# A change to a kernel

A Trainium2 kernel in raw Bass. Each change is traced through the code before it is run; then its result is given, and at the end why.

## The inputs

From the reference program:

~~~python
kernel_name = 'mk_decoder_preln_d2_seqx_r4_246d3b'
~~~

The reference program's inputs, by name, type and shape:

~~~text
x: float32 [4, 1024, 256]
ctx_1024: float32 [4, 77, 256]
fside_BxS2_0: float32 [4, 77]
mask_BxS2_bk0: bool [4, 77]
mask_BxS2_ff1: float32 [4, 77]
L0_attn_Wq: float32 [256, 256]
L0_attn_bq: float32 [256]
L0_attn_Wk: float32 [256, 256]
L0_attn_bk: float32 [256]
L0_attn_Wv: float32 [256, 256]
L0_attn_bv: float32 [256]
L0_attn_Wo: float32 [256, 256]
L0_attn_bo: float32 [256]
L0_attn_rel_W: float32 [3, 512]
L0_attn_rel_b: float32 [3]
L0_attn_logical_bias: float32 [16, 3]
L0_attn_gate_W: float32 [16, 256]
L0_attn_gate_b: float32 [16]
L0_xattn_Wq_w: float32 [256, 256]
L0_xattn_Wq_b: float32 [256]
L0_xattn_Wkv_w: float32 [512, 256]
L0_xattn_Wkv_b: float32 [512]
L0_xattn_out_w: float32 [256, 256]
L0_xattn_out_b: float32 [256]
L0_ffn_w_gate: float32 [1024, 256]
L0_ffn_w_up: float32 [1024, 256]
L0_ffn_w_down: float32 [256, 1024]
L1_attn_Wq: float32 [256, 1024]
L1_attn_Wk: float32 [256, 1024]
L1_attn_Wv: float32 [256, 1024]
L1_attn_Wb: float32 [256, 8]
L1_attn_Wa: float32 [256, 8]
L1_attn_A_log: float32 [8]
L1_attn_dt_bias: float32 [8]
L1_attn_Wg: float32 [256, 1024]
L1_attn_o_norm_w: float32 [128]
L1_attn_Wo: float32 [1024, 256]
L1_attn_W_fc: float32 [256, 1024]
L1_attn_W_proj: float32 [1024, 256]
L1_xattn_wq: float32 [256, 256]
L1_xattn_wk: float32 [256, 256]
L1_xattn_wv: float32 [256, 256]
L1_xattn_ln_gamma: float32 [256]
L1_xattn_ln_beta: float32 [256]
L1_xattn_dense_w: float32 [256, 256]
L1_xattn_dense_b: float32 [256]
L1_ffn_Wq: float32 [256, 256]
L1_ffn_Wk_c: float32 [256, 64]
L1_ffn_Wv_c: float32 [256, 64]
L1_ffn_Wk: float32 [64, 256]
L1_ffn_Wv: float32 [64, 256]
L1_ffn_Wo: float32 [256, 256]
L1_ffn_W_shared_in: float32 [256, 1024]
L1_ffn_W_shared_out: float32 [512, 256]
L1_ffn_W1_shared: float32 [256, 1024]
L1_ffn_W2_experts: float32 [8, 512, 256]
L1_ffn_Wg_gate: float32 [256, 2]
L1_ffn_We_gate: float32 [256, 8]
L1_ffn_group_bias: float32 [2]
L1_ffn_expert_bias: float32 [8]
L1_ffn_norm1_w: float32 [256]
L1_ffn_norm2_w: float32 [256]
~~~

## The kernel

This version passes the check below. Parts that the changes do not touch are left out, as marked.

~~~python
import numpy as np
from contextlib import ExitStack
import concourse.bass as bass
from concourse import mybir
F32 = mybir.dt.float32
BF16 = mybir.dt.bfloat16
ALU = mybir.AluOpType
ACT = mybir.ActivationFunctionType
AX = mybir.AxisListType
P = 128
B, S, D = 4, 1024, 256
T = B * S
TILES = T // P
TPB = S // P
KD = D // P
NH = 16
# ... lines 17 to 21 left out
    def __init__(self, eng, sem, per, turn=None):
        self.eng, self.sem, self.per, self.turn, self.n = eng, sem, per, turn, 0
# ... lines 24 to 36 left out
class Room:
# ... lines 38 to 41 left out
    def sb(self, name, shape, dt=F32):
        return self.ctx.enter_context(self.nc.sbuf_tensor(f"{self.stage}_{name}", shape, dt))
    def ps(self, name, shape, dt=F32):
        return self.ctx.enter_context(self.nc.psum_tensor(f"{self.stage}_{name}", shape, dt))
    def sem(self, name):
        self.sems.append(self.nc.alloc_semaphore(f"{self.stage}_{name}"))
        return self.sems[-1]
# ... lines 49 to 54 left out
def stage_pre0(nc, d):
    G = 4
# ... lines 57 to 60 left out
    NA = 4 + 3 * NH
    PAIRS = ((1, 0), (2, 0), (2, 1), (0, 1))
    with ExitStack() as ctx:
# ... lines 64 to 81 left out
        row = r.sb("row", [P, 4, D + NH + NA])
# ... lines 83 to 92 left out
        def need(eng, name, value):
            if value > 0:
                eng.wait_ge(m[name], value)
# ... lines 96 to 210 left out
            dve.tensor_scalar(bqs[:], bq[:], HD ** -0.5, None, ALU.mult).then_inc(m["consts"], 1)
# ... lines 212 to 220 left out
            dve.sem_inc(m["consts"], 1)
# ... lines 222 to 330 left out
def stage_attn0(nc, d):
# ... lines 332 to 341 left out
    with ExitStack() as ctx:
# ... lines 343 to 358 left out
        row = r.sb("row", [P, 2, D])
# ... lines 360 to 378 left out
        def need(eng, name, value):
            if not isinstance(value, int) or value > 0:
                eng.wait_ge(m[name], value)
# ... lines 382 to 486 left out
                link = Link(dve, m["chain"], 1, tile(v, z))
# ... lines 488 to 619 left out
def stage_mid0(nc, d):
# ... lines 621 to 624 left out
    with ExitStack() as ctx:
# ... lines 626 to 657 left out
        e = {n: [r.sem(f"{n}{z}") for z in range(4)] for n in ("in", "out")}
        block = ctx.enter_context(nc.Block())
        def need(eng, name, value):
            if value > 0:
                eng.wait_ge(m[name], value)
# ... lines 663 to 666 left out
        def _(sp):
# ... lines 668 to 702 left out
            for z in range(4):
                sp.wait_ge(e["out"][z], 16 * TILES // 4)
# ... lines 705 to 740 left out
        def _(dve):
# ... lines 742 to 746 left out
            dve.tensor_scalar(mskf[:], mskf[:], 1.0, 1e30, ALU.subtract, ALU.mult).then_inc(m["msk"], 1)
# ... lines 748 to 764 left out
            for tile in steps():
# ... lines 766 to 772 left out
                if t is not None:
                    dve.wait_ge(m["fb_done"], 2 * t + 2)
                    need(dve, "sub_done", t - 1)
                    dve.reduce_max(mx[:, t % 2], pr[:, t % 4], AX.X).then_inc(m["mx_done"], 1)
                t = tile(1)
                if t is not None:
                    dve.wait_ge(m["exp_done"], t + 1)
                    need(dve, "pr_done", t - 1)
                    dve.reduce_sum(sm[:, t % 2], pr[:, t % 4], AX.X).then_inc(m["sum_done"], 1)
# ... lines 782 to 805 left out
                if t is not None:
# ... lines 807 to 809 left out
                    dve.tensor_tensor(pr[:, t % 4, 0:12].rearrange("p (g h) k -> p g h k", g=2),
                                      sc[:, 0:2, 0:6 * SK].rearrange("p g (h k) -> p g h k", k=SK),
                                      bias.rearrange("p (o q) k -> p o q k", o=1).to_broadcast([P, 2, 6, SK]), ALU.add).then_inc(m["fb_done"], 1)
# ... lines 813 to 947 left out
def stage_ffn0(nc, d):
# ... lines 949 to 951 left out
    LAST = TILES + 6
    with ExitStack() as ctx:
# ... lines 954 to 972 left out
        m = {n: r.sem(n) for n in names.split()}
        e = {n: [r.sem(f"{n}{k}") for k in range(10 if n == "in" else 4)] for n in ("in", "out")}
# ... lines 975 to 977 left out
        def need(eng, name, value):
            if value > 0:
                eng.wait_ge(m[name], value)
# ... lines 981 to 984 left out
        def _(sp):
# ... lines 986 to 1003 left out
            for z in range(4):
                sp.wait_ge(e["out"][z], 16 * TILES // 4)
        @block.gpsimd
        def _(pool):
# ... lines 1008 to 1010 left out
            pool.memset(half[:], -0.5).then_inc(m["consts"], 1)
            pool.wait_ge(m["consts"], 1)
# ... lines 1013 to 1045 left out
        def _(dve):
            dve.wait_ge(m["consts"], 1)
# ... lines 1048 to 1062 left out
            for s, tile in steps():
                t = tile(4)
                if t is not None:
                    dve.wait_ge(m["h_done"], t + 1)
                    need(dve, "sh_done", t - 3)
                    dve.tensor_reduce(am[:, t % 4, 1:2], hh[:, t % 2], AX.X, ALU.max, apply_absolute_value=True).then_inc(m["hm_done"], 1)
# ... lines 1069 to 1079 left out
                if t is not None:
                    dve.wait_ge(m["xn_done"], t + 1)
                    need(dve, "sx_done", t - 3)
                    dve.tensor_reduce(am[:, t % 4, 0:1], xn[:, t % 2], AX.X, ALU.max, apply_absolute_value=True).then_inc(m["xm_done"], 1)
                    scales(t, 0, "xm_done", "xi_done", "xs_done")
                t = tile(3)
                if t is not None:
                    dve.wait_ge(m["sx_done"], t + 1)
                    dve.wait_ge(m["u_mm"], t + 1)
# ... lines 1089 to 1101 left out
        def _(act):
# ... lines 1103 to 1108 left out
            act.wait_ge(m["consts"], 1)
# ... lines 1110 to 1140 left out
        def _(pe):
            wg, wu = [two(wt[n][:]) for n in range(2)]
            wd = wt[2][:].rearrange("p (c n) -> p c n", c=KI)
            pe.wait_ge(m["consts"], 1)
# ... lines 1145 to 1148 left out
            for s, tile in steps():
                t = tile(3)
                if t is not None:
# ... lines 1152 to 1162 left out
                    ins.then_inc(m["u_mm"], 1)
# ... lines 1164 to 1190 left out
def stage_gdn_in(nc, d):
    NC = 3 * GD // 512
    with ExitStack() as ctx:
# ... lines 1194 to 1210 left out
        alr, gar, zero = r.sb("alr", [P, 2, P]), r.sb("gar", [P, 2, P]), r.sb("zero", [P, P])
# ... lines 1212 to 1216 left out
        m = {n: r.sem(n) for n in names.split()}
        steps = "in free va rstd sq va2 rstd2 xn xt_mm xt_c ab_mm ab_done qk_sq nq rq qkv_done out"
        e = {n: [r.sem(f"{n}{z}") for z in range(2)] for n in steps.split()}
        block = ctx.enter_context(nc.Block())
        PAIRS = TILES // 2
# ... lines 1222 to 1232 left out
        def _(sp):
            def load(p):
                for z in range(2):
                    hold(sp, r.passed, e["free"][z], p + 1)
                    sp.dma_start(x[:, z], d["x3"][bass.ds((p * 2 + z) * P, P), :]).then_inc(e["in"][z], 16)
# ... lines 1238 to 1244 left out
            for p, last in pairs(sp):
                if not last:
                    load(p + 1)
                for z in range(2):
# ... lines 1249 to 1251 left out
                    sp.dma_start(d["qkv"][bass.ds((p * 2 + z) * P, P), :], qkv[:, z]).then_inc(e["out"][z], 16)
# ... lines 1253 to 1259 left out
            for z in range(2):
                sp.wait_ge(e["out"][z], 16 * PAIRS)
        @block.gpsimd
        def _(pool):
            pool.memset(half[:], -0.5).then_inc(m["consts"], 1)
            pool.memset(zero[:], 0.0).then_inc(m["zeros"], 1)
            pool.wait_ge(m["consts"], 1)
# ... lines 1267 to 1281 left out
        def _(dve):
# ... lines 1283 to 1337 left out
            for p, last in pairs(dve):
# ... lines 1339 to 1341 left out
                for z in range(2):
                    dve.wait_ge(e["ab_mm"][z], p + 1)
                    dve.tensor_copy(ab[:, bass.ds(p * 2 + z, 1)].rearrange("p o c -> p (o c)"), pab[z][:]).then_inc(e["ab_done"][z], 1)
                    if last and z:
                        dve.wait_ge(e["ab_done"][0], PAIRS)
                        dve.wait_ge(e["ab_done"][1], PAIRS)
# ... lines 1348 to 1364 left out
            dve.wait_ge(m["zeros"], 1)
            for n in range(2):
                dve.tensor_tensor_scan(gar[:, n], alr[:, n], zero[:], 1.0, ALU.mult, ALU.add).then_inc(m["gar_done"], 1)
# ... lines 1368 to 1453 left out
def stage_gdn_core(nc, d):
    HG = 4
    NG = GH // HG
# ... lines 1457 to 1460 left out
    with ExitStack() as ctx:
# ... lines 1462 to 1474 left out
        tm, um, xm, x5 = [r.sb(n, [P, GH, W32]) for n in ("tm", "um", "xm", "x5")]
# ... lines 1476 to 1478 left out
        st, sd = r.sb("S", [P, GH, DK]), r.sb("Sd", [P, GH, DK])
# ... lines 1480 to 1486 left out
        m = {n: r.sem(n) for n in names.split()}
# ... lines 1488 to 1492 left out
        def need(eng, name, value):
            if not isinstance(value, int) or value > 0:
                eng.wait_ge(m[name], value)
# ... lines 1496 to 1560 left out
        def _(pool):
# ... lines 1562 to 1569 left out
            pool.memset(t64[:], 0.0).then_inc(m["consts"], 1)
# ... lines 1571 to 1622 left out
        def _(act):
# ... lines 1624 to 1626 left out
            for c, q, a, x in steps(act):
# ... lines 1628 to 1668 left out
                if c is not None:
                    output(1)
                    act.wait_ge(m["o_c"], c * NG + 2 * NG)
                    act.dma_start(d["o"][bass.ds(c * P, P), :], o[:, x % 2].rearrange("p h e -> p (h e)")).then_inc(m[f"out{x % 2}"], 16)
# ... lines 1673 to 1678 left out
            for z in range(2):
                act.wait_ge(m[f"out{z}"], 16 + 16 * TILES // 2)
        @block.vector
        def _(dve):
            dve.memset(st[:], 0.0).then_inc(m["s_done"], NG)
            for c, q, a, x in steps(dve):
                if x == -1:
                    dve.wait_ge(m["w_in"], 32)
                def residual(g):
# ... lines 1688 to 1690 left out
                    dve.tensor_tensor(rr[:, gs(g)], vv[:, x % 2, gs(g)], pk[g][:], ALU.subtract).then_inc(m["r_done"], 1)
# ... lines 1692 to 1771 left out
        def _(pe):
# ... lines 1773 to 1775 left out
            for c, q, a, x in steps(pe):
                if x == -1:
                    pe.wait_ge(m["consts"], 1)
# ... lines 1779 to 1872 left out
                def results(g):
                    need(pe, "dl_done", c * NG + g + 1)
                    for h in range(g * HG, g * HG + HG):
                        ins = pe.matmul(po[g][:, h % HG], att[:, 1 + x % 4, h], dl[:, h], start=False, stop=h % HG == HG - 1)
                    ins.then_inc(m["o_mm"], 1)
                    if x == TPB - 1:
                        pe.sem_inc(m["ds_done"], 1)
                        return
                    if g == 0:
                        need(pe, "kp_done", c + 1)
                    for h in range(g * HG, g * HG + HG):
                        ins = pe.matmul(pk[g][:, h % HG], kp[:, x % 4, h], dl[:, h], start=True, stop=True)
                    ins.then_inc(m["ds_done"], 1)
# ... lines 1886 to 1940 left out
def stage_gdn_out(nc, d):
    FF = 1024
    KF = FF // P
    PAIRS = TILES // 2
    with ExitStack() as ctx:
# ... lines 1946 to 1958 left out
        no, ro = r.sb("no", [P, 2, GH]), r.sb("ro", [P, 2, GH])
# ... lines 1960 to 1970 left out
        m = {n: r.sem(n) for n in names.split()}
        e = {n: [r.sem(f"{n}{k}") for k in range(3 if n == "x_in" else 2)] for n in ("x_in", "o_in", "out")}
        block = ctx.enter_context(nc.Block())
        both = lambda v: v.rearrange("p z n -> p (z n)")
        def need(eng, name, value):
            if value > 0:
                eng.wait_ge(m[name], value)
# ... lines 1978 to 1990 left out
        def _(sp):
# ... lines 1992 to 2022 left out
            for n in range(2):
                sp.wait_ge(e["out"][n], 16 * PAIRS // 2)
        @block.gpsimd
        def _(pool):
            pool.memset(eps[:, 0], 1e-5)
            pool.memset(eps[:, 1], 1e-6)
            pool.memset(half[:], -0.5).then_inc(m["consts"], 1)
            pool.wait_ge(m["consts"], 1)
            for pair in rounds():
# ... lines 2032 to 2054 left out
                if p is not None:
                    pool.wait_ge(m["nv_done"], p + 1)
                    need(pool, "on_done", 2 * p)
                    pool.tensor_tensor(both(ro[:]), both(no[:]), half[:], ALU.pow).then_inc(m["ro_done"], 1)
        @block.vector
        def _(dve):
            dve.wait_ge(m["consts"], 1)
            for pair in rounds():
# ... lines 2063 to 2117 left out
                if p is not None:
                    need(dve, "ro_done", p)
                    for z in range(2):
                        dve.wait_ge(m["sq_done"], 2 * p + z + 1)
                        dve.reduce_sum(no[:, z], sq[:, z].rearrange("p (h e) -> p h e", e=DK), AX.X).then_inc(m["no_done"], 1)
# ... lines 2123 to 2190 left out
        def _(pe):
# ... lines 2192 to 2228 left out
            def project(p, z):
# ... lines 2230 to 2232 left out
                pe.wait_ge(m["xm_done"], 2 * min(p + 1, PAIRS - 1) + z + 1)
# ... lines 2234 to 2274 left out
def stage_lin(nc, d):
    SK = 77
    NKV = D + NH
    TURN = 13
    LAST = TILES + TURN + 4
    with ExitStack() as ctx:
# ... lines 2281 to 2286 left out
        same = r.sb("same", [P, KD, NKV])
# ... lines 2288 to 2304 left out
        py = [r.ps(f"py{n}", [P, 512]) for n in range(2)]
# ... lines 2306 to 2308 left out
        m = {n: r.sem(n) for n in names.split()}
        e = {n: [r.sem(f"{n}{k}") for k in range(6 if n == "xr_in" else 4)] for n in ("x_in", "a_in", "xr_in", "att_out", "z_out", "src_out")}
        block = ctx.enter_context(nc.Block())
        def need(eng, name, value):
            if value > 0:
                eng.wait_ge(m[name], value)
# ... lines 2315 to 2320 left out
        def _(sp):
# ... lines 2322 to 2340 left out
            for s, tile in steps():
# ... lines 2342 to 2345 left out
                if j is not None:
# ... lines 2347 to 2350 left out
                    sp.dma_start(a[:, j % 4], rows[j * P:(j + 1) * P, :]).then_inc(e["a_in"][j % 4], 16)
# ... lines 2352 to 2360 left out
                if j is not None:
                    sp.wait_ge(m["z_done"], j + 1)
                    sp.dma_start(d["x5"][j * P:(j + 1) * P, :], z_[:, j % 4]).then_inc(e["z_out"][j % 4], 16)
# ... lines 2364 to 2367 left out
            for n in range(4):
                sp.wait_ge(e["z_out"][n], 16 * TILES // 4)
                sp.wait_ge(e["src_out"][n], 16 * TILES // 4)
        @block.gpsimd
        def _(pool):
# ... lines 2373 to 2378 left out
            pool.memset(half[:], -0.5).then_inc(m["consts"], 1)
            pool.wait_ge(m["consts"], 1)
# ... lines 2381 to 2409 left out
        def _(dve):
            dve.wait_ge(m["consts"], 1)
# ... lines 2412 to 2565 left out
        def _(pe):
# ... lines 2567 to 2594 left out
            pe.wait_ge(m["consts"], 1)
            for s, tile in steps():
# ... lines 2597 to 2626 left out
                if j is not None:
                    pe.wait_ge(e["a_in"][j % 4], 16 * (j // 4) + 16)
# ... lines 2629 to 2641 left out
def stage_pre1(nc, d):
    G = 4
# ... lines 2644 to 2648 left out
    with ExitStack() as ctx:
# ... lines 2650 to 2662 left out
        row = r.sb("row", [P, 2, G, D])
# ... lines 2664 to 2669 left out
        m = {n: r.sem(n) for n in names.split()}
        block = ctx.enter_context(nc.Block())
        def need(eng, name, value):
            if value > 0:
                eng.wait_ge(m[name], value)
# ... lines 2675 to 2723 left out
        def _(dve):
# ... lines 2725 to 2732 left out
            def rest(k):
# ... lines 2734 to 2736 left out
                dve.tensor_tensor(qr[:, k % 4], qf[:, k % 4], parts[:, k % 4, 0], ALU.subtract).then_inc(m["qr_done"], 1)
            def last(k):
                dve.wait_ge(m["p1_done"], k + 1)
                dve.wait_ge(m["qr_done"], k + 1)
                dve.tensor_tensor(parts[:, k % 4, 2], qr[:, k % 4], parts[:, k % 4, 1], ALU.subtract).then_inc(m["p2_done"], 1)
# ... lines 2742 to 2750 left out
        def _(act):
# ... lines 2752 to 2762 left out
            def row_copy(i, s):
# ... lines 2764 to 2766 left out
                act.activation(row[:, i % 2, s], rowp[:], ACT.Copy).then_inc(m["row_done"], 1)
# ... lines 2768 to 2843 left out
def stage_attn1(nc, d):
# ... lines 2845 to 2847 left out
    QT = W // P
    GC = GR * HD
# ... lines 2850 to 2855 left out
    with ExitStack() as ctx:
# ... lines 2857 to 2869 left out
        row = r.sb("row", [P, 2, QT, GC])
# ... lines 2871 to 2875 left out
        m = {n: r.sem(n) for n in names.split()}
# ... lines 2877 to 2929 left out
        def _(sp):
            def load_v(v, w):
                sp.dma_start(vs[:], d["v1"][bass.ds((v * 2 + w // 2) * S, S), :].rearrange("(n p) c -> p n c", p=P)).then_inc(m["vs_in"], 16)
            def negated_maxima(v, w):
                it = v * BODY + w
                pause(sp, "nt_done", it + 1)
                sp.dma_start(d["mx1"][bass.ds(it * 3, 3)].rearrange("a s i -> s a i"), nt[:]).then_inc(m["nt_out"], 16)
# ... lines 2937 to 2939 left out
            def store(v, w):
# ... lines 2941 to 2943 left out
                sp.dma_start(d["at1"][bass.ds(u * S + (w % 2) * W, W), :].rearrange("(t p) c -> p t c", p=P),
                             row[:, w % 2]).then_inc(m[f"out{w % 2}"], 16)
# ... lines 2946 to 2969 left out
        def _(pool):
# ... lines 2971 to 2977 left out
            def split(it):
# ... lines 2979 to 2982 left out
                pool.tensor_tensor(nr[:], nf[:], nt[:, 0], ALU.subtract).then_inc(m["nr_done"], 1)
# ... lines 2984 to 2986 left out
                pool.tensor_tensor(nt[:, 2], nr[:], nt[:, 1], ALU.subtract).then_inc(m["nt_done"], 1)
# ... lines 2988 to 2998 left out
        def _(dve):
            def row_maxima(v, w, n):
                for j in range(4 * n, 4 * n + 4):
                    number = (v * BODY + w) * 4 * NB + j
                    pause(dve, "max_mm", number + 1)
                    dve.reduce_max(mx[w % 2][:].rearrange("p h t a -> p (h t a)")[:, j:j + 1], bank(("row", number))[:], AX.X).then_inc(m["max_done"], 1)
            def negate(v, w):
                pause(dve, "max_done", (v * BODY + w + 1) * 4 * NB)
                dve.tensor_reduce(nm[:].rearrange("p (h t) -> p h t", h=GR), mx[w % 2][:], AX.X, ALU.max, negate=True).then_inc(m["nm_done"], 1)
# ... lines 3008 to 3011 left out
            def normalise(v, w):
# ... lines 3013 to 3016 left out
                dve.reciprocal(rs[:], o[:, :, :, HD:HD + 1]).then_inc(m["chain"], 1)
                pause(dve, "chain", it + 1)
                pause(dve, f"out{w % 2}", (v * 2 + w // 2) * 16)
                dve.tensor_tensor(row[:, w % 2].rearrange("p t (h e) -> p t h e", e=HD), o[:, :, :, 0:HD],
                                  rs[:].to_broadcast([P, QT, GR, HD]), ALU.mult).then_inc(m["row_done"], 1)
# ... lines 3022 to 3128 left out
def stage_moe(nc, d):
    HID = 512
    KH = HID // P
    NG, NE = 2, 8
    NL = NG + NE
    TOPK = 2
    BIG = 1e30
    ROUND = 12582912.0
    PAIRS = TILES // 2
    HALF = PAIRS // 2
    HT = TILES // 2
    ZERO_ROWS = NE * REGION
    SL = SLOTS
    with ExitStack() as ctx:
# ... lines 3143 to 3152 left out
        off, slot_no, slot_row = r.sb("off", [P, 2, 2, NE]), r.sb("slot_no", [P, SL]), r.sb("slot_row", [P, 2, SL])
        half = r.sb("half", [P, 2])
        zero = r.sb("zero", [P, HID])
# ... lines 3156 to 3158 left out
        acc = r.sb("acc", [P, TILES, D])
        junk = r.sb("junk", [P, 2, D])
        ssq, va, rs = [r.sb(n, [P, 2, 2]) for n in ("ssq", "va", "rs")]
        ssq2, va2, rs2 = [r.sb(n, [P, 2, 2]) for n in ("ssq2", "va2", "rs2")]
        sil, hidt, hid = r.sb("sil", [P, 2, HID]), r.sb("hidt", [P, 2, KH, 2 * P]), r.sb("hid", [P, 4, HID])
        lg, gm, em, dif, ex = r.sb("lg", [P, 2, NL]), r.sb("gm", [P, 2, 1]), r.sb("em", [P, 2, 1]), r.sb("dif", [P, 2, NL]), r.sb("ex", [P, 2, NL])
        ing, sm, pe_ = r.sb("ing", [P, 2, NE]), r.sb("sm", [P, 2, 2]), r.sb("pe", [P, 2, NE])
# ... lines 3166 to 3182 stand in the diff
        few = r.ps("few", [P, 64])
# ... lines 3184 to 3193 stand in the diff
        def need(eng, name, value):
            if value > 0:
                eng.wait_ge(m[name], value)
        def steps():
            yield None, 0
            for i in range(PAIRS):
                yield i, i + 1 if i + 1 < PAIRS else None
        def tail(s):
            n = s - SL - 4
            c, k = n // 4, n % 4
            return (c, k) if 0 <= c < HALF else None
        @block.sync
        def _(sp):
            def load_pair(p):
# ... lines 3208 to 3211 left out
                for z in range(2):
                    sp.dma_start(a[:, p % 2, z].rearrange("p (h c) -> p h c", h=4), d["at1"].rearrange("(u s) c -> u s c", s=S)
                                 [b * 4:b * 4 + 4, (ih * 2 + z) * P:(ih * 2 + z + 1) * P, :].rearrange("h p c -> p h c")).then_inc(e["a_in"][p % 2], 16)
                    sp.dma_start(src[:, p % 2, z], d["src1"][(p * 2 + z) * P:(p * 2 + z + 1) * P, :]).then_inc(e["a_in"][p % 2], 16)
            def pad(h):
                sp.wait_ge(m["table_done"], h + 1)
# ... lines 3218 to 3238 stand in the diff
            sp.dma_start(ident[:], d["ident"]).then_inc(m["id_in"], 16)
            load_pair(0)
            sp.dma_start(wo[:], rows_in(d["L1_ffn_Wo"])).then_inc(m["wo_in"], 16)
            sp.dma_start(n1[:], d["L1_ffn_norm1_w"].partition_broadcast(P)).then_inc(m["n1_in"], 16)
# ... lines 3243 to 3249 left out
            sp.dma_start(wso[:], rows_in(d["L1_ffn_W_shared_out"])).then_inc(m["wso_in"], 16)
            sp.dma_start(earlier[:], d["before"].partition_broadcast(P)).then_inc(m["const_in"], 16)
            sp.dma_start(upto[:], d["moe_upto"].partition_broadcast(P)).then_inc(m["const_in"], 16)
            sp.dma_start(upper[:], d["moe_upper"]).then_inc(m["const_in"], 16)
# ... lines 3254 to 3262 stand in the diff
            for i, nxt in steps():
                if nxt is not None and nxt + 1 < PAIRS and nxt >= 1:
                    load_pair(nxt + 1)
                if i == HALF + 1:
                    pad(0)
            for s in range(3):
                load_rows(s)
            for s in range(LAST):
                if s == 2:
# ... lines 3272 to 3284 stand in the diff
        def _(pool):
            pool.memset(ones[:], 1.0)
            pool.memset(zero[:], 0.0)
            pool.memset(half[:], -0.5).then_inc(m["consts"], 1)
            pool.wait_ge(m["consts"], 1)
# ... lines 3290 to 3293 left out
            def scatter(p):
                pool.wait_ge(m["pos_done"], p + 1)
                for z in range(2):
                    t = 2 * p + z
                    pool.wait_ge(m["mul_done"], 4 * p + 3 + z)
# ... lines 3299 to 3311 stand in the diff
                pool.tensor_tensor(rs2[:, c % 2], va2[:, c % 2], half[:], ALU.pow).then_inc(m["rs2_done"], 1)
            for i, nxt in steps():
                if nxt is not None:
# ... lines 3315 to 3329 stand in the diff
            wide = lambda v, n: v.to_broadcast([P, 2, n])
            flat = lambda v: v.rearrange("p z n -> p (z n)")
            def product(n):
                i, q = n // 4, n % 4
                dve.wait_ge(m["sil_done"], n + 1)
                if q < 2:
                    need(dve, "so_mm", i - 1)
                    out = hidt[:, i % 2, 2 * q:2 * q + 2].rearrange("p c n -> p (c n)")
                else:
                    t = 2 * i + q - 2
                    if t >= 4:
                        dve.wait_ge(e["sc_out"][t % 4], 32 * (t // 4))
                    out = hid[:, t % 4]
                dve.tensor_tensor(out, sil[:, n % 2], ub[n % 2][:], ALU.mult).then_inc(m["mul_done"], 1)
            def first_sum(p):
                dve.wait_ge(e["a_in"][p % 2], 64 * (p // 2) + 64)
# ... lines 3346 to 3360 left out
            def logits_in(p):
# ... lines 3362 to 3374 left out
                dve.tensor_tensor(dif[:, :, NG:], lg[:, :, NG:], wide(em[:], NE), ALU.subtract).then_inc(m["dif_done"], 1)
            def ranks(p):
# ... lines 3377 to 3396 left out
                if p == HALF:
                    dve.wait_ge(m["cn_mm"], 1)
# ... lines 3399 to 3408 left out
            def chosen(p, out, values):
                for k in range(TOPK):
                    ins = dve.tensor_tensor(pick[:, :, k], sel[:, 2 * p:2 * p + 2, k], values, ALU.mult)
# ... lines 3412 to 3418 stand in the diff
                dve.tensor_copy(idx[:, 2 * p:2 * p + 2], posf[:, 2 * p:2 * p + 2]).then_inc(m["pos_done"], 1)
            def first_acc(p):
                dve.wait_ge(m["so_mm"], p + 1)
                dve.tensor_tensor(acc[:, 2 * p:2 * p + 2].rearrange("p t n -> p (t n)"), flat(x[:, p % 2]), so[:], ALU.add).then_inc(m["acc0"], 1)
            def tables(h):
                dve.wait_ge(m["cn_mm"], h + 1)
                dve.tensor_copy(cnt[:], cn).then_inc(m["cnt_done"], 1)
                dve.wait_ge(m["cnt_done"], h + 1)
                link(dve.tensor_scalar(num[:], cnt[:], 1.0 / P, (P - 1) / (2.0 * P), ALU.mult, ALU.add))
# ... lines 3428 to 3430 left out
                link(dve.reduce_sum(cumi[:], sq8[:], AX.X))
                link(dve.tensor_tensor(ge[:], slot_no[:].rearrange("p (s o) -> p s o", o=1).to_broadcast([P, SL, NE]),
                                       cumi[:].rearrange("p (o f) -> p o f", o=1).to_broadcast([P, SL, NE]), ALU.is_ge))
                dve.tensor_tensor(gn[:], ge[:], num[:].rearrange("p (o f) -> p o f", o=1).to_broadcast([P, SL, NE]), ALU.mult)
                link(dve.reduce_sum(ei[:], ge[:], AX.X))
                link(dve.reduce_sum(first[:], gn[:], AX.X))
                dve.tensor_scalar(rowf[:, 0], ei[:], float(NE - 1), None, ALU.min)
                link(dve.scalar_tensor_tensor(rowf[:, 3], first[:], -float(P), slot_row[:, h], ALU.mult, ALU.add))
                link(dve.scalar_tensor_tensor(rowf[:, 2], ei[:], float(REGION), rowf[:, 3], ALU.mult, ALU.add))
# ... lines 3440 to 3470 stand in the diff
                dve.tensor_scalar(va2[:, c % 2], ssq2[:, c % 2], 1.0 / D, 1e-6, ALU.mult, ALU.add).then_inc(m["var2_done"], 1)
            def last_norm(c):
                dve.wait_ge(m["rs2_done"], c + 1)
# ... lines 3474 to 3482 left out
                dve.tensor_tensor(flat(y[:, c % 2]), flat(y[:, c % 2]), flat(x5[:, c % 2]), ALU.add).then_inc(m["out_done"], 1)
# ... lines 3484 to 3521 left out
        def _(act):
            def gate(n):
                act.wait_ge(m["u_mm"], n + 1)
                need(act, "mul_done", n - 1)
                act.activation(sil[:, n % 2], ua[n % 2][:], ACT.Silu).then_inc(m["sil_done"], 1)
# ... lines 3527 to 3543 left out
            def copy_rows(s):
                act.wait_ge(m["tb_mm"], s + 1)
                need(act, "ob_mm", s - 1)
                act.activation(rt[:, s % 2].rearrange("p k n -> p (k n)"), ua[s % 2][:], ACT.Copy).then_inc(m["rt_c"], 1)
# ... lines 3548 to 3554 stand in the diff
                act.dma_start(d["x6"][c * 2 * P:(c + 1) * 2 * P, :].rearrange("(z p) c -> p z c", p=P), y[:, c % 2]).then_inc(e["out"][c % 2], 16)
            for i, nxt in steps():
                if nxt is not None:
# ... lines 3558 to 3584 left out
        def _(pe):
            def turn_a(p):
                pe.wait_ge(e["a_in"][p % 2], 64 * (p // 2) + 64)
# ... lines 3588 to 3607 left out
            def logits(p):
# ... lines 3609 to 3612 left out
                if p == HALF:
                    pe.wait_ge(m["cnt_done"], 1)
# ... lines 3615 to 3618 left out
            def inner(n):
# ... lines 3620 to 3623 left out
                for side, bank in enumerate((ua[n % 2], ub[n % 2])):
                    if q < 2:
                        for c in range(2):
                            at_ = side * HID + (2 * q + c) * P
# ... lines 3628 to 3633 left out
                ins.then_inc(m["u_mm"], 1)
# ... lines 3635 to 3638 left out
            def counts(h):
                pe.wait_ge(m["pos_done"], (h + 1) * HALF)
                pe.matmul(cn, ones[:], cum[:, 2], start=True, stop=True).then_inc(m["cn_mm"], 1)
            def shared_out(p):
                pe.wait_ge(m["mul_done"], 4 * p + 2)
                if p == 0:
                    pe.wait_ge(m["wso_in"], 16)
                need(pe, "acc0", p)
                for z in range(2):
                    for k in range(KH):
# ... lines 3649 to 3655 stand in the diff
                    pe.wait_ge(m["rt_c"], s - 1)
                for k in range(KH):
                    ins = pe.transpose(ua[s % 2][:, k * P:(k + 1) * P], rows[:, s % 4, k * P:(k + 1) * P], ident[:])
                ins.then_inc(m["tb_mm"], 1)
            def expert(s):
                if s == 0:
                    pe.wait_ge(m["w2_in"], 16 * NE)
                if s % SL == 0:
                    pe.wait_ge(m["table_done"], s // SL + 1)
# ... lines 3665 to 3670 left out
                ins.then_inc(m["ob_mm"], 1)
            pe.wait_ge(m["id_in"], 16)
            pe.wait_ge(m["consts"], 1)
# ... lines 3674 to 3698 left out
SLOTS = T // 128 + 7
REGION = T // 2 + P
SORTED = 8 * REGION + SLOTS * P
SCRATCH = {
    "q3": ((3, D, T), BF16), "k3": ((3, D, T), BF16), "v0": ((T, D), F32), "aux": ((T, 4 + 3 * NH), F32),
    "ljd": ((3, T), F32), "attn": ((T, D), F32),
    "x1": ((T, D), F32), "x2": ((T, D), F32), "x3": ((T, D), F32), "x4": ((T, D), F32), "x5": ((T, D), F32),
    "qkv": ((T, 3 * GD), F32), "be": ((P, TILES * GH), F32), "o": ((T, GD), F32),
    "alr": ((TILES * GH, P), F32), "gar": ((TILES * GH, P), F32),
# ... lines 3708 to 3714 stand in the diff
    a = {k: np.asarray(v) for k, v in inputs.items()}
    out = {"ident": np.eye(P, dtype=np.float32)}
    out["head_mask"] = np.repeat(np.eye(NH // 2, dtype=np.float32), HD, axis=0)
    t, u = np.arange(P)[:, None], np.arange(P)[None, :]
    below = lambda n: ((t // n) % 2 == 1) & (u // n == t // n - 1)
    eye = np.eye(P, dtype=np.float32)
    fold = lambda v: v.reshape(4, 32, 4, 32)[np.arange(4), :, np.arange(4)].reshape(P, 32)
    out["eye32"] = fold(eye)
    out["levels32"] = np.stack([fold(eye - below(2 ** n)) for n in range(5)], axis=1).astype(np.float32)
    out["ctx"] = a["ctx_1024"].reshape(-1, D)
    out["mask_ff_cols"] = a["mask_BxS2_ff1"].T
    heads = np.repeat(np.eye(NH, dtype=np.float32), HD, axis=1)
    same = np.concatenate([heads.T @ heads > 0, heads.T > 0], axis=1).astype(np.float32)
    out["same_head"] = same.reshape(KD, P, -1).transpose(1, 0, 2)
    out["before"] = np.tril(np.ones((8, 8), np.float32), -1)
    out["moe_upto"] = np.tril(np.ones((8, 8), np.float32))
# ... lines 3731 to 3736 stand in the diff
    ang = (np.arange(S, dtype=np.float32)[None, :] * freq[:, None]).astype(np.float64)
    out["rope_cos"] = np.tile(np.repeat(np.cos(ang), 2, axis=0), (P // HD, 1)).astype(np.float32)
    out["rope_sin"] = np.tile(np.stack([-np.sin(ang), np.sin(ang)], axis=1).reshape(HD, S), (P // HD, 1)).astype(np.float32)
    for name in ("L1_ffn_Wq", "L1_ffn_Wk"):
        out[name + "_swapped"] = a[name].reshape(-1, D // 2, 2)[:, :, ::-1].reshape(-1, D)
    out["mask_words"] = np.repeat(a["mask_BxS2_bk0"].view(np.uint8), 4, axis=1).view(np.int32)
    out["x"] = a["x"].reshape(T, D)
# ... lines 3744 to 3757 left out
def kernel(**inputs):
# ... lines 3759 to 3769 left out
    results = run_bass_kernel_spmd(nc, [arrays], core_ids=[0]).results[0]
    return results["s_x6"].reshape(B, S, D)
~~~

## The check

Each version is built for the chip and then run in the instruction-level simulator with its race detector on. The run must end, and the outputs must be finite and agree with the reference within bounds. A version can fail by a data race, a semaphore race, a deadlock, NaN or inf, wrong values, a read of memory that it has not written, or a refusal by the build. The simulator fills memory that was never written with NaN and refuses most reads of bytes that still belong to an earlier tile.

## Change 1, to the kernel above

~~~diff
--- before.py
+++ after.py
@@ -3166,17 +3166,17 @@
         gt, eq, rank = r.sb("gt", [P, 2, NE, NE]), r.sb("eq", [P, 2, NE, NE]), r.sb("rank", [P, 2, NE])
         sel, mine, cum = r.sb("sel", [P, TILES, TOPK, NE]), r.sb("mine", [P, 2, NE]), r.sb("cum", [P, 3, NE])
         pick, posn, posf = r.sb("pick", [P, 2, TOPK, NE]), r.sb("posn", [P, 2, NE]), r.sb("posf", [P, TILES, TOPK])
-        fe, shift, moved = r.sb("fe", [P, NE]), r.sb("shift", [P, HT * TOPK, NE]), r.sb("moved", [P, HT * TOPK])
-        idx, gidx = [r.sb(n, [P, TILES, TOPK], mybir.dt.uint32) for n in ("idx", "gidx")]
-        wsel = r.sb("wsel", [P, TILES, TOPK])
+        idx = r.sb("idx", [P, TILES, TOPK], mybir.dt.uint32)
+        tag, spare, tags = r.sb("tag", [P, TILES, TOPK, 2]), r.sb("spare", [P, 2, NE + 7, 2]), r.sb("tags", [P, 4, 2])
+        home = r.sb("home", [P, 3, 1], mybir.dt.uint32)
         cnt, num, cumi = r.sb("cnt", [P, NE]), r.sb("num", [P, NE]), r.sb("cumi", [P, NE])
         sq8, ge, gn = r.sb("sq8", [P, NE, NE]), r.sb("ge", [P, SL, NE]), r.sb("gn", [P, SL, NE])
         ei, first, rowf = r.sb("ei", [P, SL]), r.sb("first", [P, SL]), r.sb("rowf", [P, 4, SL])
         padf = r.sb("padf", [P, NE])
-        table = r.sb("table", [P, 2, 2, SL], mybir.dt.int32)
+        table = r.sb("table", [P, 2, 3, SL], mybir.dt.int32)
         pads = r.sb("pads", [P, 2, NE], mybir.dt.int32)
         rows, rt, yb = r.sb("rows", [P, 4, HID]), r.sb("rt", [P, 2, KH, P]), r.sb("yb", [P, 3, D])
-        g, x5, y = r.sb("g", [P, 4, TOPK, D]), r.sb("x5", [P, 2, 2, D]), r.sb("y", [P, 2, 2, D])
+        g, x5, y = r.sb("g", [P, 2, TOPK, 2, D]), r.sb("x5", [P, 2, 2, D]), r.sb("y", [P, 2, 2, D])
         ua, ub = [[r.ps(f"{n}{k}", [P, HID]) for k in range(2)] for n in ("ua", "ub")]
         turned = r.ps("turned", [P, 2, KD, P])
         wop, so = r.ps("wop", [P, 2 * D]), r.ps("so", [P, 2 * D])
@@ -3184,10 +3184,10 @@
         lp, pf, cn = few[:, 0:2 * NL], few[:, 2 * NL:2 * NL + 2 * NE], few[:, 2 * NL + 2 * NE:2 * NL + 3 * NE]
         names = ("id_in wo_in wi0_in wi1_in wso_in wl_in n1_in n2_in const_in w2_in consts "
                  "at_mm at_c wo_mm xs_done sq_done var_done rs_done x_done xt_mm xt_c l_mm dif_done ex_done m_done pf_mm pos_done "
-                 "u_mm sil_done mul_done so_mm acc0 cn_mm cnt_done table_done gidx_done pad_out zero_out chain "
+                 "tag_in u_mm sil_done mul_done so_mm acc0 cn_mm cnt_done table_done pad_out zero_out home_done chain "
                  "tb_mm rt_c ob_mm y_copy acc1 acc2 sq2_done var2_done rs2_done yn_done out_done")
         m = {n: r.sem(n) for n in names.split()}
-        e = {n: [r.sem(f"{n}{k}") for k in range(c)] for n, c in (("a_in", 2), ("sc_out", 4), ("row_in", 4), ("y_out", 3), ("g_in", 4),
+        e = {n: [r.sem(f"{n}{k}") for k in range(c)] for n, c in (("a_in", 2), ("sc_out", 4), ("tag_out", 2), ("row_in", 4), ("y_out", 3), ("g_in", 2),
                                                                  ("x5_in", 2), ("out", 2))}
         block = ctx.enter_context(nc.Block())
         LAST = 2 * SL
@@ -3218,21 +3218,32 @@
                 for n in range(NE):
                     row = sp.value_load(pads[0:1, h, n:n + 1], min_val=0, max_val=2 * SORTED - P)
                     sp.dma_start(d["hid_s"][bass.ds(row, P), :], zero[:]).then_inc(m["pad_out"], 16)
+                    sp.dma_start(d["tag_s"][bass.ds(row, P), :], spare[:, h, n]).then_inc(m["pad_out"], 16)
             def load_rows(s):
                 h = s // SL
                 if s % SL == 0:
                     for n in range(4):
                         sp.wait_ge(e["sc_out"][n], 32 * HT * (h + 1) // 4)
-                    sp.wait_ge(m["pad_out"], 16 * NE * (h + 1))
+                    for n in range(2):
+                        sp.wait_ge(e["tag_out"][n], 32 * HT * (h + 1) // 2)
+                    sp.wait_ge(m["pad_out"], 32 * NE * (h + 1))
                     if h == 0:
-                        sp.wait_ge(m["zero_out"], 32)
+                        sp.wait_ge(m["zero_out"], 64)
                 need(sp, "tb_mm", s - 3)
                 row = sp.value_load(table[0:1, h, 1, s % SL:s % SL + 1], min_val=0, max_val=2 * SORTED - P)
                 sp.dma_start(rows[:, s % 4], d["hid_s"][bass.ds(row, P), :]).then_inc(e["row_in"][s % 4], 16)
-            def store_rows(s):
-                h, at_ = s // SL, s % SL * P
-                sp.wait_ge(m["y_copy"], s + 1)
-                sp.dma_start(d[f"y_s{h}"][at_:at_ + P, :], yb[:, s % 3]).then_inc(e["y_out"][s % 3], 16)
+                need(sp, "y_copy", s - 3)
+                row = sp.value_load(table[0:1, h, 2, s % SL:s % SL + 1], min_val=0, max_val=2 * SORTED - P)
+                sp.dma_start(tags[:, s % 4], d["tag_s"][bass.ds(row, P), :]).then_inc(e["row_in"][s % 4], 16)
+            def load_results(c):
+                h = c // HALF
+                if c % HALF == 0:
+                    for n in range(3):
+                        sp.wait_ge(e["y_out"][n], 16 * (h + 1) * SL // 3)
+                need(sp, "acc2", c - 1)
+                for k in range(TOPK):
+                    at_ = k * T + c * 2 * P
+                    sp.dma_start(g[:, c % 2, k], d["y_t"][at_:at_ + 2 * P, :].rearrange("(z p) c -> p z c", p=P)).then_inc(e["g_in"][c % 2], 16)
             def load_x5(c):
                 need(sp, "out_done", c - 1)
                 sp.dma_start(x5[:, c % 2], d["x5"][c * 2 * P:(c + 1) * 2 * P, :].rearrange("(z p) c -> p z c", p=P)).then_inc(e["x5_in"][c % 2], 16)
@@ -3254,9 +3265,14 @@
             sp.dma_start(off[:], d["moe_off"].partition_broadcast(P)).then_inc(m["const_in"], 16)
             sp.dma_start(slot_no[:], d["moe_slot"].partition_broadcast(P)).then_inc(m["const_in"], 16)
             sp.dma_start(slot_row[:], d["moe_slot_row"].partition_broadcast(P)).then_inc(m["const_in"], 16)
+            sp.dma_start(tag[:], d["moe_tag"]).then_inc(m["tag_in"], 16)
+            sp.dma_start(spare[:], d["moe_spare"]).then_inc(m["tag_in"], 16)
+            sp.wait_ge(m["tag_in"], 32)
+            sp.wait_ge(m["consts"], 1)
             for h in range(2):
-                sp.wait_ge(m["consts"], 1)
-                sp.dma_start(d["hid_s"][h * SORTED + ZERO_ROWS:h * SORTED + ZERO_ROWS + P, :], zero[:]).then_inc(m["zero_out"], 16)
+                at_ = h * SORTED + ZERO_ROWS
+                sp.dma_start(d["hid_s"][at_:at_ + P, :], zero[:]).then_inc(m["zero_out"], 16)
+                sp.dma_start(d["tag_s"][at_:at_ + 7 * P, :].rearrange("(n p) c -> p n c", p=P), spare[:, h, NE:]).then_inc(m["zero_out"], 16)
             for n in range(NE):
                 sp.dma_start(w2[:, :, n], rows_in(d["L1_ffn_W2_experts"][n])).then_inc(m["w2_in"], 16)
             sp.dma_start(n2[:], d["L1_ffn_norm2_w"].partition_broadcast(P)).then_inc(m["n2_in"], 16)
@@ -3272,13 +3288,15 @@
                     pad(1)
                 if s + 3 < LAST:
                     load_rows(s + 3)
-                if s >= 1:
-                    store_rows(s - 1)
                 if tail(s) and tail(s)[1] == 0:
+                    load_results(tail(s)[0])
                     load_x5(tail(s)[0])
-            store_rows(LAST - 1)
+            for c in range(HALF, HALF + 2):
+                load_x5(c)
             for c in range(HALF, PAIRS):
-                load_x5(c)
+                load_results(c)
+                if c >= HALF + 2:
+                    load_x5(c)
             for n in range(2):
                 sp.wait_ge(e["out"][n], 16 * PAIRS // 2)
         @block.gpsimd
@@ -3299,13 +3317,12 @@
                     for k in range(TOPK):
                         pool.indirect_dma_start(d["hid_s"], bass.IndirectOffsetOnAxis(idx[:, t, k:k + 1], 0), hid[:, t % 4], None
                                                 ).then_inc(e["sc_out"][t % 4], 16)
-            def gather(c):
-                for z in range(2):
-                    t = 2 * c + z
-                    need(pool, "acc2", t - 3)
-                    for k in range(TOPK):
-                        pool.indirect_dma_start(g[:, t % 4, k], None, d[f"y_s{c // HALF}"], bass.IndirectOffsetOnAxis(gidx[:, t, k:k + 1], 0)
-                                                ).then_inc(e["g_in"][t % 4], 16)
+                        pool.indirect_dma_start(d["tag_s"], bass.IndirectOffsetOnAxis(idx[:, t, k:k + 1], 0), tag[:, t, k], None
+                                                ).then_inc(e["tag_out"][t % 2], 16)
+            def results(s):
+                pool.wait_ge(m["home_done"], s + 1)
+                pool.wait_ge(m["y_copy"], s + 1)
+                pool.indirect_dma_start(d["y_t"], bass.IndirectOffsetOnAxis(home[:, s % 3], 0), yb[:, s % 3], None).then_inc(e["y_out"][s % 3], 16)
             def last_root(c):
                 pool.wait_ge(m["var2_done"], c + 1)
                 need(pool, "yn_done", 2 * (c - 1))
@@ -3315,15 +3332,12 @@
                     root(nxt)
                 if i is not None:
                     scatter(i)
-            for h in range(2):
-                for n in range(3):
-                    pool.wait_ge(e["y_out"][n], 16 * (h + 1) * SL // 3)
-                pool.wait_ge(m["gidx_done"], h + 1)
-                for c in range(h * HALF, h * HALF + HALF):
-                    gather(c)
-                    if c > h * HALF:
-                        last_root(c - 1)
-                last_root(h * HALF + HALF - 1)
+            for s in range(LAST):
+                results(s)
+                if tail(s) and tail(s)[1] == 2:
+                    last_root(tail(s)[0])
+            for c in range(HALF, PAIRS):
+                last_root(c)
         @block.vector
         def _(dve):
             link = Link(dve, m["chain"], 0)
@@ -3412,7 +3426,9 @@
                 link(ins)
                 return dve.reduce_sum(out, pick[:], AX.X)
             def places(p):
-                link(chosen(p, wsel[:, 2 * p:2 * p + 2], pe_[:]))
+                if p == 0:
+                    dve.wait_ge(m["tag_in"], 32)
+                link(chosen(p, tag[:, 2 * p:2 * p + 2, :, 1], pe_[:]))
                 dve.wait_ge(m["pf_mm"], p + 1)
                 link(dve.tensor_tensor(posn[:], pf.rearrange("p (z n) -> p z n", z=2), off[:, p // HALF], ALU.add))
                 link(chosen(p, posf[:, 2 * p:2 * p + 2], posn[:]))
@@ -3440,31 +3456,22 @@
                 dve.tensor_scalar(rowf[:, 1], rowf[:, 2], float(h * SORTED + ZERO_ROWS), None, ALU.min)
                 link(dve.tensor_tensor(padf[:], cnt[:], off[:, h, 0], ALU.add))
                 dve.tensor_copy(pads[:, h], padf[:])
-                dve.tensor_copy(table[:, h], rowf[:, 0:2]).then_inc(m["table_done"], 1)
-                here = lambda v: v[:, h * HT:(h + 1) * HT].rearrange("p t k -> p (t k)")
-                link(dve.tensor_tensor(fe[:], cumi[:], num[:], ALU.subtract))
-                link(dve.scalar_tensor_tensor(fe[:], fe[:], float(P), off[:, h, 0], ALU.mult, ALU.subtract))
-                link(dve.tensor_tensor(shift[:], sel[:, h * HT:(h + 1) * HT].rearrange("p t k n -> p (t k) n"),
-                                       fe[:].rearrange("p (o n) -> p o n", o=1).to_broadcast([P, HT * TOPK, NE]), ALU.mult))
-                link(dve.reduce_sum(moved[:], shift[:], AX.X))
-                link(dve.tensor_tensor(moved[:], moved[:], here(posf), ALU.add))
-                dve.tensor_copy(here(gidx), moved[:]).then_inc(m["gidx_done"], 1)
+                dve.tensor_copy(table[:, h], rowf[:, 0:3]).then_inc(m["table_done"], 1)
             def copy_out(s):
-                dve.wait_ge(m["ob_mm"], s + 1)
+                dve.wait_ge(e["row_in"][s % 4], 32 * (s // 4) + 32)
                 if s >= 3:
                     dve.wait_ge(e["y_out"][s % 3], 16 * (s // 3))
-                dve.tensor_copy(yb[:, s % 3], ub[s % 2][:, 0:D]).then_inc(m["y_copy"], 1)
+                dve.tensor_copy(home[:, s % 3], tags[:, s % 4, 0:1]).then_inc(m["home_done"], 1)
+                dve.wait_ge(m["ob_mm"], s + 1)
+                dve.tensor_scalar(yb[:, s % 3], ub[s % 2][:, 0:D], tags[:, s % 4, 1:2], None, ALU.mult).then_inc(m["y_copy"], 1)
             def gathered(c):
                 if c == 0:
                     dve.wait_ge(m["acc0"], PAIRS)
-                for k, name in enumerate(("acc1", "acc2")):
-                    for z in range(2):
-                        t = 2 * c + z
-                        if k == 0:
-                            dve.wait_ge(e["g_in"][t % 4], 32 * (t // 4) + 32)
-                        else:
-                            dve.wait_ge(m["acc1"], t + 1)
-                        dve.scalar_tensor_tensor(acc[:, t], g[:, t % 4, k], wsel[:, t, k:k + 1], acc[:, t], ALU.mult, ALU.add).then_inc(m[name], 1)
+                dve.wait_ge(e["g_in"][c % 2], 32 * (c // 2) + 32)
+                both = acc[:, 2 * c:2 * c + 2]
+                dve.tensor_tensor(both, both, g[:, c % 2, 0], ALU.add).then_inc(m["acc1"], 1)
+                dve.wait_ge(m["acc1"], c + 1)
+                dve.tensor_tensor(both, both, g[:, c % 2, 1], ALU.add).then_inc(m["acc2"], 1)
             def last_variance(c):
                 dve.wait_ge(m["sq2_done"], 2 * c + 2)
                 need(dve, "rs2_done", c - 1)
@@ -3548,7 +3555,7 @@
             def last_squares(c):
                 need(act, "var2_done", c - 1)
                 for z in range(2):
-                    act.wait_ge(m["acc2"], 2 * c + z + 1)
+                    act.wait_ge(m["acc2"], c + 1)
                     act.activation(junk[:, z], acc[:, 2 * c + z], ACT.Square, accum_out=ssq2[:, c % 2, z:z + 1]).then_inc(m["sq2_done"], 1)
             def store(c):
                 act.wait_ge(m["out_done"], c + 1)
@@ -3649,7 +3656,7 @@
                         ins = pe.matmul(so[:, z * D:(z + 1) * D], hidt[:, p % 2, k, z * P:(z + 1) * P], wso[:, k], start=k == 0, stop=k == KH - 1)
                 ins.then_inc(m["so_mm"], 1)
             def turn_rows(s):
-                pe.wait_ge(e["row_in"][s % 4], 16 * (s // 4) + 16)
+                pe.wait_ge(e["row_in"][s % 4], 32 * (s // 4) + 32)
                 if s < 2:
                     pe.wait_ge(m["mul_done"], 4 * PAIRS)
                 else:
@@ -3708,7 +3715,7 @@
     "src1": ((T, D), F32), "q1": ((3, B * D, S), BF16), "k1": ((3, B * D, S), BF16), "v1": ((4 * T, D // 4), F32),
     "mx1": ((3 * 2 * NH, 16, P), BF16), "at1": ((4 * T, D // 4), F32),
     "latt": ((B * NH, S, HD), F32),
-    "hid_s": ((2 * SORTED, 512), F32), "y_s0": ((SLOTS * P, D), F32), "y_s1": ((SLOTS * P, D), F32),
+    "hid_s": ((2 * SORTED, 512), F32), "tag_s": ((2 * SORTED, 2), F32), "y_t": ((2 * T + 30 * P, D), F32),
     "x6": ((T, D), F32),
 }
 def layout(inputs):
@@ -3731,6 +3738,12 @@
     out["moe_upper"] = np.triu(np.ones((P, P), np.float32), 1)
     region = np.arange(2)[:, None] * SORTED + np.arange(8)[None, :] * REGION
     out["moe_off"] = np.repeat(region[:, None], 2, axis=1).astype(np.float32)
+    tag = np.zeros((P, TILES, 2, 2), np.float32)
+    tag[..., 0] = np.arange(P)[:, None, None] + P * np.arange(TILES)[None, :, None] + T * np.arange(2)[None, None, :]
+    out["moe_tag"] = tag
+    spare = np.zeros((P, 2, 15, 2), np.float32)
+    spare[..., 0] = 2 * T + np.arange(P)[:, None, None] + P * np.arange(30).reshape(1, 2, 15)
+    out["moe_spare"] = spare
     out["moe_slot"] = np.arange(SLOTS, dtype=np.float32)
     out["moe_slot_row"] = (np.arange(2)[:, None] * SORTED + np.arange(SLOTS)[None, :] * P).astype(np.float32)
     freq = 1.0 / np.float32(10000.0) ** (np.arange(0, HD, 2, dtype=np.float32) / np.float32(HD))
~~~

### Trace

1. Hunks in order.
   - Buffers: `fe`, `shift`, `moved`, `gidx` and `wsel` go. `tag`, `spare`, `tags` and `home` come, `table` gains a third row, and `g` is reshaped.
   - Semaphores: `tag_in`, `home_done` and `tag_out` (2) come, `gidx_done` goes, and `g_in` drops from 4 to 2.
   - SP: `pad` also writes tags. `load_rows` waits on tags and loads them. `store_rows` becomes `load_results`. The constant loads and the tail are reordered.
   - Pool: `scatter` also scatters tags, and `results(s)` scatters `yb` to `y_t`, replacing `gather`.
   - DVE: weights go into `tag[..., 1]`, `tables` is shorter, `copy_out` casts `home` and scales, and `gathered` adds.
   - ACT and PE: wait counts change. DRAM: `tag_s`, `y_t`, `moe_tag` and `moe_spare` are new.

2. Constants. T=4096, TILES=32, PAIRS=16, HALF=8, HT=16, SL=39, LAST=78, REGION=2176, SORTED=22400, ZERO_ROWS=17408. SBUF shrinks: `shift` alone was 1024 bytes per partition, while `tag` is 512 and `spare` 240. `g` stays at 8192 bytes. No space question remains.

3. Do all tag rows that a slot loads exist? For a used slot, `rowf[:, 2]` is ei*2176 + h*22400 + (s - first)*128, inside the expert's region. Rows below the count come from the scatter, and the 128 after it come from `spare[:, h, n]`. For an unused slot ei is 8, so the row is h*22400 + 17408 + (s - total)*128. A half has 4096 entries, so total is at least 32 and at most seven slots are unused. `spare[:, h, NE:]` writes exactly 7*128 rows there. The highest start is 22400+17408+768=40576, below 2*SORTED-P=44672. All of these rows are written.

4. Are the home rows unique? Real entries use p + 128t + 4096k, below 8192. Spares use 8192 + p + 128*(15h+n), below 8192+3840=12032, and `y_t` has 2*4096+30*128=12032 rows. No index repeats inside one scatter. Spare weights are 0 and the spare hidden rows are zero, so the products are finite.

5. `table[:, h] <- rowf[:, 0:3]`: `rowf[:, 2]` is linked, and `rowf[:, 1]` precedes the linked `padf`. Shapes [P,3,SL] agree. The int32 values stay under 2^24.

6. `places`: p=0 waits `tag_in` 32, which is both loads, before writing `tag[..., 1]`. The weight write is linked, and `pos_done` comes later on DVE. Pool waits `pos_done` before it sends `tag[:, t, k]`. The tag source is never rewritten afterwards.

7. `row_in[s % 4]`: it now rises by 32 per slot. Slot 4's row load needs `tb_mm` 1, and PE's `turn_rows(0)` waited for 32 first. Its tag load needs `y_copy` 1, and DVE's `copy_out(0)` also waited for 32. Slot 4's increments therefore cannot stand in for slot 0's. The same gates protect `tags[:, s % 4]`, because the `home` cast precedes `y_copy` on DVE.

8. `y_out[s % 3]`: `copy_out(3)` waits for 16 before rewriting `home[:, 0]` and `yb[:, 0]`, and `results(3)` needs `home_done` 4. One scatter per semaphore is in flight at a time. `load_results(0)` waits for 208 on each, 13 scatters, which slot 39 and later cannot fill early. The last slots, 75 to 77, bring each to 416.

9. `yb` scaling reads one PSUM tensor plus `tags[:, s % 4, 1:2]`, a [P,1] scalar. That is legal for VectorE. `home` is cast to uint32 on DVE and sent by Pool after `home_done`.

10. `g_in[c % 2]`: two DMAs of 16 per c. `load_results(2)` needs `acc2` 1, after `gathered(0)` waited 32. For c=15 DVE waits 32*7+32=256, which matches 8 loads. ACT waits `acc2` c+1, one increment per pair. These agree.

11. Could SP stall for ever? Its first `load_results(0)` is at s=43, with rows up to 46 already requested, and it needs slots below 39. `load_rows(s+3)` needs `y_copy` s. In the tail, `load_x5(9)` needs `out_done` 8, all of which comes from c below 8. `load_results(10)` precedes `load_x5(10)`. Pool's `last_root(0)` comes after `results(45)`, so DVE can still reach `copy_out(48)`. DVE's loop is left out, so its exact place for `last_variance` is not shown. No cycle shows in the printed lines.

12. `pad_out`: `pad(0)` adds 16 increments of 16, so 256. `load_rows(0)` waits 32*8=256 on SP before SP issues `pad(1)`. `zero_out` 64 is the total of four DMAs. Both waits are unambiguous.

13. `tag_out[t % 2]`: can different increments meet the wait? Each tile adds 32. `load_rows(0)` waits `32 * HT * (h + 1) // 2` = 256 on each. Even tiles 0,2,...,14 total exactly 256, and tile 16 adds more to the same semaphore. What holds tile 16's tag scatter until tile 14's has landed?

14. The gates on tile 16 in `scatter(8)` are `pos_done` 9 and `mul_done` 35. The product for t=16 waits `e["sc_out"][0]` for 128, meaning the hidden scatters of tiles 0,4,8,12 landed. It says nothing about tag scatters. `tag_out` is a new name, so no unchanged line can wait on it. Its only wait is SP's in `load_rows`, and Pool's scatters of the second half do not depend on that wait.

15. Does Pool's issue order close it? The Trainium skill's DMA page says a transfer runs on up to 16 engines finishing independently, with SWDGE posting one increment from each. It warns that two DMAs in flight sharing a semaphore can satisfy the earlier wait. Increments are ordered within one SDMA engine, but nothing orders different engines. Suppose one engine is late with tile 14's k=1 tag share while another has finished tile 16's k=0 share. Then 256 is reached with tile 14 incomplete. Tiles 15 and 17 do the same on `tag_out[1]`.

16. Does waiting on `sc_out` next to it repair the count? `sc_out[2]` reaching 128 proves that tile 14's hidden scatters landed. Tile 14's k=1 tag scatter is issued after its k=1 hidden scatter, so that proof does not cover it. The final value 512 for h=1 is the whole total and is safe; only the h=0 wait looks open in the printed lines.

17. Consequence, if it is open: `load_rows` could read tag rows of the first half still being written, a DRAM race behind the semaphore race. The ambiguous wait itself would be met first. `hid_s` avoids this because `product` gates each reuse of `sc_out[t % 4]`; `tag_out` has no such gate.

18. Weighing. Addresses, weights, the padding scheme, buffer reuse and tail order hold in the printed lines. The one likely fault found is the `tag_out` reuse, unguarded in the printed lines, across the half boundary at tiles 14/16 and 15/17. The forecast is a semaphore race reported at SP's first-half tag wait, unless the checker takes Pool's DMAs as completing in issue order.

Verdict before the run: it fails with a semaphore race (chance of passing: 30 in 100).

### Result

The version passed the check. It also gave the right result on a Trainium2 chip.

## Why change 1 passed

A near version failed with a data race:

~~~text
RaceCondition: Single-core race (core 0)
WRITE(s_y_t) without proper synchronization with prior op WRITE(s_y_t) that updates moe_y_out1 to 208, but this WRITE only waited on moe_y_out1 >= 192 since its last clear or decrement (128 increments before that are not counted). Both are SDMA packets (numbered per (queue, engine) ring, over the whole run, in the order their producers registered them): prior is packet #165 on SWDGE queue 0 (qPoolDynamic) engine 0; current is packet #166 on SWDGE queue 0 (qPoolDynamic) engine 0: same ring (engine 0), but no packet from #165 up to (not including) #166 carries DMB or WB, and a bit on the later p [cut]
[cut]
~~~

From that version to this one:

~~~diff
--- before.py
+++ after.py
@@ -3168,5 +3168,5 @@
         pick, posn, posf = r.sb("pick", [P, 2, TOPK, NE]), r.sb("posn", [P, 2, NE]), r.sb("posf", [P, TILES, TOPK])
         idx = r.sb("idx", [P, TILES, TOPK], mybir.dt.uint32)
-        tag, spare, tags = r.sb("tag", [P, TILES, TOPK, 2]), r.sb("spare", [P, 2, NE + 1, 2]), r.sb("tags", [P, 4, 2])
+        tag, spare, tags = r.sb("tag", [P, TILES, TOPK, 2]), r.sb("spare", [P, 2, NE + 7, 2]), r.sb("tags", [P, 4, 2])
         home = r.sb("home", [P, 3, 1], mybir.dt.uint32)
         cnt, num, cumi = r.sb("cnt", [P, NE]), r.sb("num", [P, NE]), r.sb("cumi", [P, NE])
@@ -3174,5 +3174,5 @@
         ei, first, rowf = r.sb("ei", [P, SL]), r.sb("first", [P, SL]), r.sb("rowf", [P, 4, SL])
         padf = r.sb("padf", [P, NE])
-        table = r.sb("table", [P, 2, 2, SL], mybir.dt.int32)
+        table = r.sb("table", [P, 2, 3, SL], mybir.dt.int32)
         pads = r.sb("pads", [P, 2, NE], mybir.dt.int32)
         rows, rt, yb = r.sb("rows", [P, 4, HID]), r.sb("rt", [P, 2, KH, P]), r.sb("yb", [P, 3, D])
@@ -3234,4 +3234,5 @@
                 sp.dma_start(rows[:, s % 4], d["hid_s"][bass.ds(row, P), :]).then_inc(e["row_in"][s % 4], 16)
                 need(sp, "y_copy", s - 3)
+                row = sp.value_load(table[0:1, h, 2, s % SL:s % SL + 1], min_val=0, max_val=2 * SORTED - P)
                 sp.dma_start(tags[:, s % 4], d["tag_s"][bass.ds(row, P), :]).then_inc(e["row_in"][s % 4], 16)
             def load_results(c):
@@ -3272,5 +3273,5 @@
                 at_ = h * SORTED + ZERO_ROWS
                 sp.dma_start(d["hid_s"][at_:at_ + P, :], zero[:]).then_inc(m["zero_out"], 16)
-                sp.dma_start(d["tag_s"][at_:at_ + P, :], spare[:, h, NE]).then_inc(m["zero_out"], 16)
+                sp.dma_start(d["tag_s"][at_:at_ + 7 * P, :].rearrange("(n p) c -> p n c", p=P), spare[:, h, NE:]).then_inc(m["zero_out"], 16)
             for n in range(NE):
                 sp.dma_start(w2[:, :, n], rows_in(d["L1_ffn_W2_experts"][n])).then_inc(m["w2_in"], 16)
@@ -3456,5 +3457,5 @@
                 link(dve.tensor_tensor(padf[:], cnt[:], off[:, h, 0], ALU.add))
                 dve.tensor_copy(pads[:, h], padf[:])
-                dve.tensor_copy(table[:, h], rowf[:, 0:2]).then_inc(m["table_done"], 1)
+                dve.tensor_copy(table[:, h], rowf[:, 0:3]).then_inc(m["table_done"], 1)
             def copy_out(s):
                 dve.wait_ge(e["row_in"][s % 4], 32 * (s // 4) + 32)
@@ -3715,5 +3716,5 @@
     "mx1": ((3 * 2 * NH, 16, P), BF16), "at1": ((4 * T, D // 4), F32),
     "latt": ((B * NH, S, HD), F32),
-    "hid_s": ((2 * SORTED, 512), F32), "tag_s": ((2 * SORTED, 2), F32), "y_t": ((2 * T + 18 * P, D), F32),
+    "hid_s": ((2 * SORTED, 512), F32), "tag_s": ((2 * SORTED, 2), F32), "y_t": ((2 * T + 30 * P, D), F32),
     "x6": ((T, D), F32),
 }
@@ -3741,6 +3742,6 @@
     tag[..., 0] = np.arange(P)[:, None, None] + P * np.arange(TILES)[None, :, None] + T * np.arange(2)[None, None, :]
     out["moe_tag"] = tag
-    spare = np.zeros((P, 2, 9, 2), np.float32)
-    spare[..., 0] = 2 * T + np.arange(P)[:, None, None] + P * np.arange(18).reshape(1, 2, 9)
+    spare = np.zeros((P, 2, 15, 2), np.float32)
+    spare[..., 0] = 2 * T + np.arange(P)[:, None, None] + P * np.arange(30).reshape(1, 2, 15)
     out["moe_spare"] = spare
     out["moe_slot"] = np.arange(SLOTS, dtype=np.float32)
~~~

The easiest place to break is the scatter of slot results into `y_t`. `results(s)` waits only on `home_done` and `y_copy`, so scatters of neighbouring slots on different `y_out` semaphores can be in flight together. They must name disjoint rows.

The near version cast `rowf[:, 0:2]` and loaded tags from row 1, which `ALU.min` clamps to `h * SORTED + ZERO_ROWS`. Every unused slot of a half therefore fetched the one block `spare[:, h, NE]` and scattered to the same 128 home rows. In the message, `moe_y_out1` reaching 208 is the 13th scatter on that semaphore, slot 37; packet #166 is likely slot 38's. `copy_out(37)` had waited for 192, slot 34's value, and nothing waited for slot 37.

This version loads tags from unclamped `table[0:1, h, 2, ...]`. A half has at least 32 used slots of 39, so seven blocks `spare[:, h, NE:]` suffice. The 30 spare blocks carry distinct homes up to 12031 in a `y_t` of 12032 rows. Hidden rows may stay clamped, because they are only read.

The deciding rule is in the message and in the DMA page of the Trainium skill: two DMAs on one ring are not ordered by that ring, so overlapping writes need a completion wait.

The trace in hindsight. The forecast rested on steps 13 to 17: `tag_out[t % 2]` might reach 256 through tile 16 before tile 14 has landed. The steps take both boundary pairs as open, and at least one is closed. By the DMA page of the Trainium skill, an engine's semaphore increment lands only after every earlier write from that engine, and a Pool DMA posts one increment from each of the 16. `load_rows(0)` also waits for 128 on `sc_out[3]`, which `product` keeps tile 19 from filling, so tile 15's hidden scatters have landed on every engine, and with them tile 14's earlier tag scatters. Step 14's "It says nothing about tag scatters" is therefore too strong, step 16 looked only at `sc_out[2]`, and the fault that steps 15 and 18 name at tiles 14/16 does not exist. What no printed gate covers is tile 15's k=1 tag scatter, issued after its last hidden scatter, with tile 17 adding to `tag_out[1]`. Step 18 turned it into an expected report, with nothing printed showing that the checker counts partial increments of Pool's DMAs this way. The checker reported nothing for either pair.

Step 4 stopped short: "No index repeats inside one scatter". It never asked whether two scatters share rows, though step 8 allowed one in flight per `y_out` semaphore, hence up to three together. Step 3 had the needed fact, distinct tag rows for at most seven unused slots, but did not contrast `rowf[:, 2]` with the clamped `rowf[:, 1]`. Those lines close the real risk.

To carry over. When padded slots become indirect DMA writes, check that destination rows are disjoint across all scatters that can be in flight, not only inside one; a clamped address that is harmless for reads can make writes collide.
